# A change to a kernel

A Trainium2 kernel in raw Bass. Each change is traced through the code before it is run; then its result is given, and at the end why.

## The inputs

From the reference program:

~~~python
kernel_name = 'mk_xattn_ffn_d2_seqx_r8_e7f5ba'
~~~

The reference program's inputs, by name, type and shape:

~~~text
x: float32 [16, 128, 256]
ctx_2048: float32 [16, 128, 256]
mask_Bx1x2048_fk1: float32 [16, 1, 256]
L0_xattn_ssm_kernel: float32 [16, 256]
L0_xattn_D: float32 [16]
L0_ffn_gate_w: float32 [1024, 256]
L0_ffn_gate_b: float32 [1024]
L0_ffn_val_w: float32 [1024, 256]
L0_ffn_val_b: float32 [1024]
L0_ffn_out_w: float32 [256, 1024]
L0_ffn_out_b: float32 [256]
L1_xattn_Wq: float32 [128, 128]
L1_xattn_bq: float32 [128]
L1_xattn_Wk: float32 [128, 128]
L1_xattn_bk: float32 [128]
L1_xattn_Wv: float32 [128, 128]
L1_xattn_bv: float32 [128]
L1_ffn_Wc: float32 [512, 256]
L1_ffn_temperature: float32 []
L1_ffn_genes: float32 [512, 32]
L1_ffn_Wd: float32 [256, 32]
L1_ffn_Wu: float32 [256, 32]
L1_ffn_norm_w: float32 [256]
L1_ffn_scale: float32 []
~~~

## The kernel

This version passes the check below. Parts that the changes do not touch are left out, as marked.

~~~python
from contextlib import ExitStack
import concourse.bass as bass
from concourse import mybir
F32 = mybir.dt.float32
BF16 = mybir.dt.bfloat16
U32 = mybir.dt.uint32
ALU = mybir.AluOpType
ACT = mybir.ActivationFunctionType
AX = mybir.AxisListType
P = 128
MAGIC = 12582912.0
LN_EPS = 1e-5
RMS_EPS = 1.1920928955078125e-07
NEG = 1000000.0
GONE = -1.0e30
# ... lines 16 to 26 left out
def build(nc, a, out):
    B, C, L = a["x"].shape
    H, HD = a["ssm"].shape[0], C // a["ssm"].shape[0]
    HID = a["gate_w"].shape[0]
    G, GD = a["genes"].shape
    KL, KH, KG = L // P, HID // P, G // P
    QB, UNITS = B // 4, 4 * H
    NC = 4
    QK_SCALE = 1.0 / float(HD) ** 0.5
    TOEP_AT = (0, 2, 4, 8, 12, 16)
    SEQUENCES = [("x", 0), ("x", 1), ("ctx", 0), ("ctx", 1)] + [(kind, n) for n in range(2, B // 2) for kind in ("x", "ctx")]
    TERM_Q, TERM_K = (0, 0, 0, 1, 1, 2), (0, 1, 2, 0, 1, 0)
    NT = len(TERM_Q)
    GRP, HALF = H // 2, P // 2
    ROWS = HD * NT
    ROW_MASK, ROW_MAX = ROWS, ROWS + NT
# ... lines 43 to 50 left out
    with ExitStack() as ctx:
# ... lines 52 to 55 left out
        pairs = [ctx.enter_context(nc.psum_tensor(f"pair{i}", [P, 1024], F32)) for i in range(2)]
        banks = [pair[:, 512 * i:512 * (i + 1)] for pair in pairs for i in range(2)]
        banks += [ctx.enter_context(nc.psum_tensor(f"bank{i}", [P, 512], F32)) for i in range(4, 8)]
        ident = sb("ident", [P, P])
# ... lines 60 to 65 left out
        wduT = sb("wduT", [P, 2 * L])
# ... lines 67 to 77 left out
        temp_scale = sb("temp_scale", [P, 2])
# ... lines 79 to 89 left out
        mask_rows = sb("mask_rows", [B, L])
        aug = sb("aug", [B, 2, L])
        aug_rest = sb("aug_rest", [B, 2, L])
        aug_parts = sb("aug_parts", [B, 2, 3, L], BF16)
        abs_sum = sb("abs_sum", [P, 3])
        one_rows = sb("one_rows", [3, GRP, L], BF16)
        stat6_all = sb("stat6_all", [P, B, 6])
        mv_all = sb("mv_all", [P, B, 2])
        rstd_all = sb("rstd_all", [P, B])
        shift_all = sb("shift_all", [P, B])
# ... lines 100 to 102 left out
        kv = [sb(f"kv{k}", [P, KL * QB, HD, HD]) for k in range(2)]
        prod = [sb(f"prod{k}", [P, KL * QB, HD, HD]) for k in range(2)]
        neg_magic = sb("neg_magic", [P, 1])
        ones = sb("ones", [P, P])
        ctx_all = sb("ctx_all", [P, B, L])
        x_all = yT[:].rearrange("p q s b c -> p (q s b c)").rearrange("p (b l) -> p b l", l=L)
        spare = {"w_raw": w_raw[:].rearrange("p a n -> p (a n)"), "cT": cT[:].rearrange("p q s b c -> p (q s b c)"),
                 "qT": qT[:].rearrange("p q s b c -> p (q s b c)"), "toep": toep[:].rearrange("p h l -> p (h l)"),
                 "ctx_all": ctx_all[:].rearrange("p b l -> p (b l)"),
                 "w_int0": w_int[0][:].bitcast(F32), "w_int1": w_int[1][:].bitcast(F32), "w_int2": w_int[2][:].bitcast(F32)}
        used = dict.fromkeys(spare, 0)
        def inside(tile, shape, dt=F32):
            n = 1
            for m in shape[1:]:
                n *= m
            words = n if dt == F32 else n // 2
            view = spare[tile][:, used[tile]:used[tile] + words]
            used[tile] += words
            assert used[tile] <= spare[tile].shape[1]
            view = view if dt == F32 else view.bitcast(dt)
            names = "abcd"[:len(shape) - 1]
            if len(names) == 1:
                return view
            return view.rearrange(f"p ({' '.join(names)}) -> p {' '.join(names)}", **dict(zip(names, shape[1:])))
        def ring(n, tile, shape, dt=F32):
            return [inside(tile, shape, dt) for _ in range(n)]
# ... lines 129 to 132 left out
        mask_b = [sb(f"mask_b{k}", [P, L]) for k in range(NC)]
        s6 = [sb(f"s6_{k}", [P, P], BF16) for k in range(2)]
        v_aug = [sb(f"v_aug{k}", [P, KL, H, 32]) for k in range(2)]
        KS = [sb(f"KS{k}", [P, GRP, L], BF16) for k in range(3)]
        mask32_all = sb("mask32_all", [P, B, 32])
        den32 = [sb(f"den32_{k}", [P, 32]) for k in range(2)]
        x1 = ring(2, "ctx_all", [P, L])
        x1b = ring(2, "ctx_all", [P, L])
        xq = ring(2, "ctx_all", [P, L])
        xqT = inside("ctx_all", [P, KL, P], BF16)
        s6T = inside("ctx_all", [P, P], BF16)
# ... lines 144 to 149 stand in the diff
        QS = ring(3, "w_raw", [P, GRP, L], BF16)
        ctx_b += ring(NC - 2, "w_raw", [P, L])
        qk = inside("w_int0", [P, 2, L])
        qk_rest = inside("w_int0", [P, 2, L])
        qk_parts = [inside(f"w_int{k + 1}", [P, 3, 2, L], BF16) for k in range(2)]
        neg_max = inside("w_int1", [P, KL, H])
        nm_rest = inside("w_int1", [P, KL, H])
        nm_parts = inside("w_int1", [P, KL, 2, 3, GRP], BF16)
        nm_rows = inside("w_int2", [P, L], BF16)[0:6 * GRP, :]
        exprT = inside("w_int2", [P, P])
        probs = ring(4, "cT", [P, 2, L * KL])
        o_quad = inside("qT", [P, 4, L])
        o_nat = ring(2, "qT", [P, L])
        o_den = ring(2, "qT", [P, L])
        x3 = ring(3, "qT", [P, L])
        xr = ring(3, "qT", [P, L])
        xrT = inside("qT", [P, KL, P])
        down = inside("qT", [P, L])
        logits = ring(2, "toep", [P, G])
        left = inside("toep", [P, G])
        e_all = inside("toep", [P, G])
        e_left = inside("toep", [P, G])
        w_top = inside("toep", [P, G])
        wT = inside("toep", [P, KG, P])
        dx = inside("toep", [P, L])
        dxu = inside("toep", [P, L])
        res = [sb(f"res{k}", [P, L]) for k in range(2)]
# ... lines 177 to 179 left out
        def s(name):
            if name not in made:
                made[name] = ctx.enter_context(nc.semaphore(name))
            return made[name]
        (MEAN1, VAR1, RSTD1, NM1, MEAN2, VAR2, RSTD2, NM2, MEAN3, VAR3, RSTD3, NM3, QX, SX, SG, KAPPA, QH, RH, SH, SO,
         NB, WS, RS, R0) = range(24)
        def col(b, n, m=1):
            return st[:, b % 2, n:n + m]
        bank16 = [b[:].bitcast(BF16) for b in banks]
        M, SC, O, X5, X6, X7 = pairs[0], pairs[1], banks[4], banks[5], banks[6], banks[7]
# ... lines 190 to 197 stand in the diff
            pe.wait_ge(s("ident_ready"), 1)
            pe.sem_inc(s("ident_ready"), -1)
            def sequence(n):
                kind, at = SEQUENCES[n]
                if kind == "x":
                    pe.wait_ge(s("xn_ready"), at + 1)
                    batches = [x_all[:, 2 * at + b, :] for b in range(2)]
                else:
                    pe.wait_ge(s("mirrored"), at + 1)
                    batches = [res[b][:] for b in range(2)]
                if n >= 2:
                    pe.wait_ge(s(f"seq_T{n % 2}_taken"), n // 2)
                for b in range(2):
                    for sh in range(KL):
                        to = (KL * b + sh) * P
                        mm = pe.transpose(banks[6 + n % 2][:, to:to + P], batches[b][:, sh * P:(sh + 1) * P], ident[:])
                mm.then_inc(s(f"seq_T{n % 2}_ready"), 1)
            def convolve(u):
# ... lines 216 to 220 left out
                bank, n = banks[2 + u % 2], QB * HD * HD
                for lh in range(KL):
                    for sh in range(lh + 1):
                        mm = pe.matmul(bank[:, lh * n:(lh + 1) * n], toep[:, h, (lh - sh) * P:(lh - sh + 1) * P],
                                       rhs[:, sh, :], start=(sh == 0), stop=(sh == lh))
# ... lines 226 to 230 left out
            def weights_T(n):
                pe.wait_ge(s("w_int_ready"), n + 1)
                for half in range(2):
                    if n:
                        pe.wait_ge(s("w_T_taken"), 2 * n + half - 1)
                    for m in range(8):
                        if n < 2:
                            at = (4 * half + m % 4) * L + (m // 4) * P
                        else:
                            at = (m % 2) * HID + (4 * half + m // 2) * P
                        mm = pe.transpose(bank16[half][:, m * P:(m + 1) * P], w_int[n][:, at:at + P], ident16[:])
# ... lines 242 to 245 left out
            def projection_weights(m):
# ... lines 247 to 250 left out
                for n in range(3):
                    pe.transpose(banks[0][:, n * P:(n + 1) * P], small_raw[:, n, :], ident[:])
# ... lines 253 to 270 left out
            for u in range(H):
# ... lines 272 to 274 left out
                if u == GAMMA_AT:
                    pe.wait_ge(s("ones_ready"), 1)
                    pe.wait_ge(s("abs_sum_ready"), 1)
                    pe.matmul(X5[:, 0:3], ones[:], abs_sum[:], start=True, stop=True).then_inc(s("gamma_sum_ready"), 1)
# ... lines 279 to 282 left out
            def take5(*user):
                if turn5:
                    pe.wait_ge(s("x5_free"), len(turn5))
                else:
                    pe.wait_ge(s("gammas_ready"), 1)
                turn5[user] = len(turn5) + 1
            def take6(*user):
                if turn6:
                    pe.wait_ge(s("x6_free"), len(turn6))
                else:
                    pe.wait_ge(s("seq_T0_taken"), B // 2)
                turn6[user] = len(turn6) + 1
            def take7(*user):
                if turn7:
                    pe.wait_ge(s("x7_free"), len(turn7))
                else:
                    pe.wait_ge(s("seq_T1_taken"), B // 2)
                turn7[user] = len(turn7) + 1
            def take_o(*user):
                if turn_o:
                    pe.wait_ge(s("o_free"), len(turn_o))
# ... lines 304 to 325 left out
            def gate(b, half):
# ... lines 327 to 332 left out
                ffn_in(X5, 512 * half).then_inc(s("gate_ready"), 1)
            def value(b, half):
# ... lines 335 to 337 left out
                ffn_in(X6, HID + 512 * half).then_inc(s("value_ready"), 1)
            def transpose_hidden(b):
# ... lines 340 to 343 left out
                for half, bank in enumerate((X5, X6)):
                    pe.wait_ge(s("hq_ready"), 2 * b + half + 1)
                    for m in range(4):
                        n = 4 * half + m
                        mm = pe.transpose(bank[:, m * P:(m + 1) * P], hid[:, n * P:(n + 1) * P], ident[:])
                    mm.then_inc(s("hidT_filled"), 1)
            def ffn_product(b):
# ... lines 351 to 354 left out
                take5("ffn", b)
                for k in range(KH):
                    if k == KH // 2:
                        pe.wait_ge(s("x6_free"), turn6["hid", b])
                    mm = pe.matmul(X5[:, 0:L], hqT[:, k, :], woT[:, k, :], start=(k == 0), stop=(k == KH - 1))
                mm.then_inc(s("ffn_ready"), 1)
            def project_qk(b):
# ... lines 362 to 365 left out
                pe.wait_ge(s(f"ctx{b % NC}_loaded"), 32 * (b // NC + 1))
                pe.wait_ge(s("xn2_ready"), b + 1)
                take6("qk", b)
                pe.matmul(X6[:, L:2 * L], wqkvT[:, 1, :], ctx_b[b % NC], start=True, stop=True)
                pe.matmul(X6[:, 0:L], wqkvT[:, 0, :], xn2, start=True, stop=True).then_inc(s("qk_bank_ready"), 1)
            def project_v(b):
# ... lines 372 to 376 left out
                pe.wait_ge(s(f"ctx{b % NC}_loaded"), 32 * (b // NC + 1))
                take7("v", b)
                pe.matmul(X7[:, 0:KL * C], ones16[:], bv3[:].unsqueeze(1).broadcast_to([P, KL, C]), start=True, stop=False)
                for sh in range(KL):
                    cols = slice(sh * P, (sh + 1) * P)
                    mm = pe.matmul(X7[:, cols], ctx_b[b % NC][:, cols], wqkvT[:, 2, :], start=False, stop=(sh == KL - 1))
                mm.then_inc(s("v_bank_ready"), 1)
            def maxima(b, g):
# ... lines 385 to 390 left out
                if b or g:
                    pe.wait_ge(s("max_free"), GRP * b + g)
                for th in range(KL):
                    for j in range(2):
                        rows, at = tops[j], 2 * L * j + th * L
                        mm = pe.matmul(M[:, at:at + L], QS[b % 3][rows, g, th * P:(th + 1) * P], KS[b % 3][rows, g, :],
                                       start=True, stop=True)
                mm.then_inc(s("max_ready"), 1)
            def scores(b, g):
                if not live(b):
                    return
                if b == 0 and g == 0:
# ... lines 403 to 414 stand in the diff
                if not live(b):
                    return
                if q == 0:
                    pe.wait_ge(s("x7_free"), turn7["v", b])
                pe.wait_ge(s("scores_free"), GRP * b + 2 * q + 2)
                take_o("values", b, q)
                for sh in range(KL):
                    for jj in range(4):
# ... lines 423 to 428 stand in the diff
                pe.wait_ge(s("nm_parts_ready"), b + 1)
                take_o("maxima", b)
                for th in range(KL):
                    at = th * P
                    mm = pe.transpose(bank16[4][0:6 * GRP, at:at + P],
                                      nm_parts[:, th].rearrange("p j n g -> p (j n g)"), ident16[:])
                mm.then_inc(s("nm_T_ready"), 1)
            def transpose_xr(b):
# ... lines 437 to 439 left out
                take7("xr", b)
                for n in range(KL):
                    mm = pe.transpose(X7[:, n * P:(n + 1) * P], xr[b % 3][:, n * P:(n + 1) * P], ident[:])
                mm.then_inc(s("xrT_filled"), 1)
            def logits_product(b):
# ... lines 445 to 447 left out
                for k in range(KL):
                    mm = pe.matmul(X7[:], xrT[:, k, :], wcT[:, k, :], start=(k == 0), stop=(k == KL - 1))
                mm.then_inc(s("logits_filled"), 1)
            def transpose_weights(b):
                if not live(b):
                    return
                pe.wait_ge(s("w_ready"), b + 1)
                take7("weights", b)
                for k in range(KG):
                    mm = pe.transpose(X7[:, k * P:(k + 1) * P], w_top[:, k * P:(k + 1) * P], ident[:])
                mm.then_inc(s("wT_filled"), 1)
            def expressed(b):
                if not live(b):
                    return
                take7("expressed", b)
                for k in range(KG):
                    mm = pe.matmul(X7[GD * k:GD * (k + 1), 0:P], genes[:, k, :], wT[:, k, :], start=True, stop=True)
                mm.then_inc(s("expr_filled"), 1)
            def down_up(b):
# ... lines 467 to 473 stand in the diff
                gate(m - 2, 0)
                logits_product(m - 10)
                maxima(m - 7, 1)
                value(m - 2, 0)
                later_convolve(m - 2, 0)
# ... lines 479 to 495 left out
                values(m - 8, 0)
# ... lines 497 to 500 left out
                values(m - 8, 1)
# ... lines 502 to 504 left out
                down_up(m - 11)
# ... lines 506 to 510 left out
                values(m - 8, 2)
# ... lines 512 to 516 left out
                values(m - 8, 3)
                project_v(m - 6)
            for m in range(18, B + 11):
# ... lines 520 to 534 left out
                scores(m - 8, 2)
                values(m - 8, 0)
                scores(m - 8, 3)
                transpose_xq(m - 1)
                maxima(m - 7, 4)
# ... lines 540 to 545 stand in the diff
                ffn_product(m - 3)
# ... lines 547 to 556 stand in the diff
        def _(sp):
            def load_sequences(q):
                batches = slice(QB * q, QB * (q + 1))
                sp.dma_start(x_all[:, batches, :], a["x"][batches].rearrange("b c l -> c b l")).then_inc(s(f"x_quarter{q}_in"), 16)
                sp.dma_start(ctx_all[:, batches, :], a["ctx"][batches].rearrange("b c l -> c b l")
# ... lines 562 to 587 left out
            for n, b in enumerate((a["gate_b"], a["val_b"])):
# ... lines 589 to 591 left out
            for n, w in enumerate((a["wq"], a["wk"], a["wv"])):
                sp.dma_start(small_raw[:, n, :], w).then_inc(s("small_in"), 16)
            sp.dma_start(wc_raw[:], a["wc"].rearrange("(k p) d -> p k d", p=P)).then_inc(s("small_in"), 16)
            for n, w in enumerate((a["wd"], a["wu"])):
# ... lines 596 to 600 left out
            for n, src in enumerate((a["temperature"], a["scale"])):
                sp.dma_start(temp_scale[:, n:n + 1], bass.AP(src.tensor, 0, [[0, P], [1, 1]])).then_inc(s("small_in"), 16)
            sp.dma_start(out_b[:], bass.AP(a["out_b"].tensor, 0, [[0, P], [1, L]])).then_inc(s("small_in"), 16)
            for n, src in enumerate((a["bq"], a["bk"])):
# ... lines 605 to 607 left out
            for k in range(3):
                for j in range(2):
                    sp.dma_start(KS[k][HALF * j + ROW_MAX:HALF * j + ROW_MAX + 3, :, :], one_rows[:]
# ... lines 611 to 636 left out
            def load_x(b):
                if not live(b):
                    return
                if b >= 2:
                    sp.wait_ge(s("x7_free"), turn7["y", b - 2])
                sp.dma_start(x_b[b % 2][:], a["x"][b]).then_inc(s(f"x_b{b % 2}_loaded"), 16)
            def load_context(b):
                if not live(b):
                    return
                k = b % NC
                if 2 <= b < NC:
                    sp.wait_ge(s("w_int_ready"), 3)
                if b >= NC:
                    sp.wait_ge(s("v_bank_ready"), b - NC + 1)
                    sp.wait_ge(s("x6_free"), turn6["qk", b - NC])
                sp.dma_start(ctx_b[k], a["ctx"][b]).then_inc(s(f"ctx{k}_loaded"), 16)
                sp.dma_start(mask_b[k][:], bass.AP(a["mask"].tensor, b * L, [[0, P], [1, L]])).then_inc(
                    s(f"ctx{k}_loaded"), 16)
            def write_qk_parts(b):
# ... lines 656 to 662 left out
                for run in (3, 2, 1):
                    terms = slice(first, first + run)
                    sp.dma_start(scr_q[k, :, terms, :], qk_parts[k][:, TERM_Q[first], 0:1, :].broadcast_to([P, run, L])
# ... lines 666 to 668 left out
            def load_stacked_qk(b):
# ... lines 670 to 673 left out
                if b >= 3:
                    sp.wait_ge(s("scores_ready"), GRP * (b - 2))
# ... lines 676 to 678 left out
                at = b * (2 * NT * L)
                for j in range(2):
                    rows = slice(HALF * j + ROW_MASK, HALF * j + ROW_MASK + NT)
                    sp.dma_start(QS[n][rows, :, :], bass.AP(scr_mask.tensor, at, [[L, NT], [0, GRP], [1, L]])
                                 ).then_inc(loaded, 16)
                    sp.dma_start(KS[n][rows, :, :], bass.AP(scr_mask.tensor, at + NT * L, [[L, NT], [0, GRP], [1, L]])
# ... lines 685 to 687 left out
                for j in range(2):
                    rows = slice(HALF * j, HALF * j + ROWS)
                    sp.dma_start(QS[n][rows, :, :], scr_q[k].rearrange(stacked, g=GRP, j=2)[j]).then_inc(loaded, 16)
                    sp.dma_start(KS[n][rows, :, :], scr_k[k].rearrange(stacked, g=GRP, j=2)[j]).then_inc(loaded, 16)
            def load_max_rows(b):
                if not live(b):
                    return
                sp.wait_ge(s("o_free"), turn_o["maxima", b])
                for j in range(2):
# ... lines 697 to 703 stand in the diff
                if b >= 2:
                    sp.wait_ge(s(f"o_nat{k}_loaded"), 32 * (b // 2))
                for jj in range(4):
# ... lines 707 to 713 stand in the diff
                if b >= 2:
                    sp.wait_ge(s(f"den{k}_written"), 16 * (b // 2))
                    sp.wait_ge(s("x3_ready"), b - 1)
                at = k * H * (HD + 1) * L + HD * L
                sp.dma_start(den32[k][:], bass.AP(scr_o.tensor, at, [[(HD + 1) * L, H], [32, L // 32], [1, 32]])
# ... lines 719 to 731 stand in the diff
                sp.dma_start(o_den[k], bass.AP(scr_r.tensor, k * H * L, [[L, H], [0, HD], [1, L]])
                             ).then_inc(s(f"o_nat{k}_loaded"), 16)
            def write_result(b):
                if not live(b):
                    return
                sp.wait_ge(s("res_ready"), b + 1)
                sp.dma_start(out[b], res[b % 2][:]).then_inc(s(f"res{b % 2}_out"), 16)
# ... lines 739 to 751 left out
            for m in range(18, B + 14):
# ... lines 753 to 762 left out
            for k in range(2):
                sp.wait_ge(s(f"res{k}_out"), 16 * (B // 2))
        @block.gpsimd
        def _(pool):
            pool.memset(ident[:], 0.0)
# ... lines 768 to 771 left out
            for m in (ident, ident16):
# ... lines 773 to 776 left out
            pool.tensor_tensor(toep_row[:, P:P + 1], toep_row[:, P:P + 1], d_col[:], ALU.add).then_inc(
# ... lines 778 to 783 left out
            def rstd_quarter(q):
                batches = slice(QB * q, QB * (q + 1))
# ... lines 786 to 826 left out
            def products(u):
# ... lines 828 to 834 left out
                pool.tensor_tensor(kv[u % 2][:], ch.unsqueeze(3).broadcast_to(shape), ch.unsqueeze(2).broadcast_to(shape),
                                   ALU.mult).then_inc(s("kv_ready"), 1)
# ... lines 837 to 854 left out
            def normalise(b, src, dst, mean, out_col, scale, add, done):
# ... lines 856 to 860 left out
                pool.tensor_scalar(dst, src, col(b, out_col + 1), col(b, out_col), ALU.add, ALU.mult).then_inc(s(done), 1)
# ... lines 862 to 868 left out
            def add_output_bias(b):
                if not live(b):
                    return
                pool.wait_ge(s("x7_free"), turn7["y", b])
                if b >= 2:
                    pool.wait_ge(s("x5_free"), turn5["ffn", b - 2])
                pool.tensor_tensor(x1b[b % 2], x1[b % 2], out_b[:], ALU.add).then_inc(s("x1b_ready"), 1)
            def quantise_x(b):
# ... lines 877 to 879 left out
                pool.tensor_scalar(xq[b % 2], xq[b % 2], col(b, SX), MAGIC, ALU.mult, ALU.add).then_inc(s("xq_ready"), 1)
            def scale_parts(b):
# ... lines 882 to 888 left out
                pool.tensor_copy(s6[k][:, 0:3], col(b, SX).broadcast_to([P, 3]))
                pool.tensor_scalar(col(b, SG), col(b, QX), gammas[:, 0:1], 0.5, ALU.mult, ALU.mult)
                pool.drain()
                pool.tensor_tensor(col(b, R0), col(b, SX), s6[k][:, 0:1], ALU.subtract)
                pool.tensor_scalar(col(b, KAPPA), col(b, QX), gammas[:, 1:2], col(b, SG), ALU.mult, ALU.mult)
                pool.drain()
                pool.tensor_copy(s6[k][:, 3:5], col(b, R0).broadcast_to([P, 2]))
                pool.drain()
                pool.tensor_tensor(s6[k][:, 5:6], col(b, R0), s6[k][:, 3:4], ALU.subtract).then_inc(s("s6_ready"), 1)
            def gate_times_value(b, half):
# ... lines 899 to 901 left out
                pool.wait_ge(s("x5_free"), turn5["gate", b, half])
                pool.wait_ge(s("x6_free"), turn6["value", b, half])
                pool.tensor_tensor(h, h, val[half], ALU.mult).then_inc(s("hid_ready"), 1)
            def output_scale(b):
# ... lines 906 to 908 left out
                pool.tensor_scalar(col(b, SO), col(b, QH), gammas[:, 2:3], 1.0 / 127.0, ALU.mult, ALU.mult
                                   ).then_inc(s("so_ready"), 1)
            def normalise_x2(b):
# ... lines 912 to 916 left out
                normalise(b, x2[:, b % 6, :], xn2, MEAN2, RSTD2, 1.0, LN_EPS, "xn2_ready")
# ... lines 918 to 925 left out
            def split_maxima(b):
                if not live(b):
                    return
                pool.wait_ge(s("max_free"), GRP * (b + 1))
                if b >= 1:
                    pool.wait_ge(s("nm_T_ready"), b)
# ... lines 932 to 939 stand in the diff
                pool.tensor_tensor(o_nat[k], o_nat[k], o_den[k], ALU.mult)
                pool.drain()
                pool.tensor_tensor(x3[b % 3], x2[:, b % 6, :], o_nat[k], ALU.add).then_inc(s("x3_ready"), 1)
            def normalise_x3(b):
                if not live(b):
                    return
# ... lines 946 to 966 stand in the diff
                    pool.wait_ge(s(f"res{b % 2}_out"), 16 * (b // 2))
                pool.tensor_tensor(res[b % 2][:], dxu, x3[b % 3], ALU.add).then_inc(s("res_ready"), 1)
            for m in range(18):
                final_sum(m - 12)
                later_products(m - 2, 0)
# ... lines 972 to 992 left out
            for m in range(18, B + 12):
                add_output_bias(m - 2)
                scale_parts(m - 1)
                final_sum(m - 12)
                chosen_weights(m - 11)
                gate_times_value(m - 2, 0)
                quantise_x(m - 1)
                output_scale(m - 3)
# ... lines 1001 to 1006 stand in the diff
                split_maxima(m - 7)
                normalise_x2(m - 4)
        @block.scalar
        def _(act):
            def copy_query(n):
# ... lines 1012 to 1019 left out
            def mirror_context(n):
# ... lines 1021 to 1024 left out
                for b in range(2):
                    mm = act.activation(res[b][:].rearrange("p (k l) -> p k l", l=P),
                                        ctx_all[:, 2 * n + b, :].rearrange("p (k l) -> p k l", l=P)[:, :, ::-1], ACT.Copy)
                mm.then_inc(s("mirrored"), 1)
            def normalise_pair(n):
                act.wait_ge(s("shift_ready"), 2 * n // QB)
                for b in (2 * n, 2 * n + 1):
                    mm = act.activation(x_all[:, b, :], x_all[:, b, :], ACT.Identity, scale=rstd_all[:, b:b + 1],
                                        bias=shift_all[:, b:b + 1])
# ... lines 1034 to 1051 left out
            def quantise_weights(n):
                act.activation(w_raw[:, n, :], w_raw[:, n, :], ACT.Copy, scale=inv_gammas[:, n:n + 1], bias=MAGIC)
                act.drain()
                act.activation(w_int[n][:], w_raw[:, n, :], ACT.Sign, bias=neg_magic[:]).then_inc(s("w_int_ready"), 1)
# ... lines 1056 to 1070 left out
            def copy_projection_weights(m):
# ... lines 1072 to 1078 left out
                act.activation(wduT[:], banks[1][:], ACT.Copy).then_inc(s("w_T_taken"), 1)
# ... lines 1080 to 1099 left out
            def copy_xqT(b):
# ... lines 1101 to 1103 left out
                act.activation(xqT.rearrange("p k t -> p (k t)"), X5[:, 0:L], ACT.Copy, bias=-MAGIC)
                act.activation(s6T, bank16[5][:, 2 * L:2 * L + P], ACT.Copy).then_inc(s("x5_free"), 1)
            def tanh_gate(b, half):
# ... lines 1107 to 1109 left out
                act.activation(tanh_g, X5[:], ACT.Tanh, scale=col(b, SG)).then_inc(s("tanh_ready"), 1)
            def copy_value(b, half):
# ... lines 1112 to 1116 left out
                act.activation(val[half], X6[:], ACT.Copy).then_inc(s("x6_free"), 1)
            def quantise_hidden(b):
# ... lines 1119 to 1121 left out
                for half in range(2):
                    cols = slice(512 * half, 512 * (half + 1))
                    act.activation(hid[:, cols], hid[:, cols], ACT.Copy, scale=col(b, SH), bias=MAGIC
                                   ).then_inc(s("hq_ready"), 1)
            def copy_hidden_T(b, half):
                if not live(b):
                    return
                bank, free = ((X5, "x5_free"), (X6, "x6_free"))[half]
                act.wait_ge(s("hidT_filled"), 2 * b + half + 1)
                act.activation(hqT[:, 4 * half:4 * half + 4, :].rearrange("p k t -> p (k t)"), bank[:], ACT.Copy,
                               bias=-MAGIC).then_inc(s(free), 1)
            def value_operand(b):
# ... lines 1134 to 1138 left out
                for k in range(KL):
                    mm = act.activation(v_aug[b % 2][:, k, :, 0:HD], X7[:, k * C:(k + 1) * C].rearrange("p (h d) -> p h d", d=HD),
                                        ACT.Copy, scale=mask_cols[:, k, b:b + 1])
                mm.then_inc(s("x7_free"), 1)
            def copy_max_rows(b):
# ... lines 1144 to 1148 left out
                act.activation(nm_rows, bank16[4][0:6 * GRP, 0:L], ACT.Copy).then_inc(s("o_free"), 1)
            def exps(b, g):
                if not live(b):
                    return
                done = 4 * b + g // 2 - 1
# ... lines 1154 to 1160 stand in the diff
                act.wait_ge(s("o_ready"), 4 * b + q + 1)
                if q == 0 and b >= 1:
                    act.wait_ge(s(f"o{(b - 1) % 2}_written"), 64 * ((b - 1) // 2 + 1))
                act.activation(o_quad[:, q, :], O[:, 0:L], ACT.Copy).then_inc(s("o_free"), 1)
            def copy_xrT(b):
# ... lines 1166 to 1168 left out
                act.activation(xrT.rearrange("p k t -> p (k t)"), X7[:, 0:L], ACT.Copy).then_inc(s("x7_free"), 1)
            def copy_logits(b):
# ... lines 1171 to 1173 left out
                if b >= 2:
                    act.wait_ge(s("best_struck"), 4 * (b - 2) + 1)
                act.activation(logits[b % 2], X7[:], ACT.Copy).then_inc(s("x7_free"), 1)
            def exp_logits(b):
                if not live(b):
                    return
                act.wait_ge(s("nb_ready"), b + 1)
                if b >= 1:
                    act.wait_ge(s("w_ready"), b)
                act.activation(e_all, logits[b % 2], ACT.Exp, bias=col(b, NB), scale=temp_scale[:, 0:1])
# ... lines 1184 to 1191 stand in the diff
                if not live(b):
                    return
                act.wait_ge(s("wT_filled"), b + 1)
                act.activation(wT.rearrange("p k t -> p (k t)"), X7[:], ACT.Copy).then_inc(s("x7_free"), 1)
            def copy_exprT(b):
# ... lines 1197 to 1199 left out
                act.activation(exprT, X7[:, 0:P], ACT.Copy).then_inc(s("x7_free"), 1)
            def tanh_down(b):
                if not live(b):
                    return
                act.wait_ge(s("down_up_filled"), b + 1)
                act.wait_ge(s("rs_ready"), b + 1)
                if b >= 1:
                    act.wait_ge(s("dx_ready"), b)
                act.activation(down, X7[:, 0:L], ACT.Tanh, scale=col(b, RS)).then_inc(s("down_ready"), 1)
# ... lines 1209 to 1241 left out
            for m in range(18, B + 13):
# ... lines 1243 to 1272 left out
        def _(dve):
# ... lines 1274 to 1281 left out
            def copy_sequence(kind, n):
                i = SEQUENCES.index((kind, n))
                to = (qT if kind == "x" else cT)[:, n // 2, :, 2 * n % QB:2 * n % QB + 2, :]
# ... lines 1285 to 1300 left out
            def apply_query(u):
# ... lines 1302 to 1311 left out
                dve.tensor_tensor(prod[u % 2][:], banks[2 + u % 2][:].rearrange("p (r j i) -> p r j i", j=HD, i=HD),
                                  qh.unsqueeze(2).broadcast_to([P, KL * QB, HD, HD]), ALU.mult).then_inc(s("conv_free"), 1)
# ... lines 1314 to 1343 left out
            for k in range(KL):
                up = wdu_raw[:, 1, k].rearrange("p r g -> p (r g)")
# ... lines 1346 to 1356 left out
            def moments_of(b, n, mean, done):
                dve.wait_ge(s(f"st6_{n}_ready"), b + 1)
                dve.bn_aggr(col(b, mean, 2), st6[:, n, :]).then_inc(s(done), 1)
            def first_sum(b):
# ... lines 1361 to 1367 left out
                dve.tensor_tensor(x1[b % 2], X7[:, 0:L], x_b[b % 2][:], ALU.add).then_inc(s("x7_free"), 1)
            def gather_x1(b):
                if not live(b):
                    return
                dve.wait_ge(s("x7_free"), turn7["y", b])
# ... lines 1373 to 1386 left out
            def quantum_x(b):
# ... lines 1388 to 1390 left out
                dve.tensor_scalar(col(b, QX), col(b, QX), 1e-5, 1.0 / 127.0, ALU.max, ALU.mult).then_inc(s("qx_ready"), 1)
            def scale_x(b):
# ... lines 1393 to 1395 left out
                dve.reciprocal(col(b, SX), col(b, QX)).then_inc(s("sx_ready"), 1)
            def open_gate(b, half):
# ... lines 1398 to 1402 left out
                dve.scalar_tensor_tensor(hid[:, 512 * half:512 * (half + 1)], tanh_g, 1.0, X5[:], ALU.add, ALU.mult
                                         ).then_inc(s("x5_free"), 1)
# ... lines 1405 to 1412 left out
            def quantum_hidden(b):
# ... lines 1414 to 1416 left out
                dve.tensor_scalar(col(b, QH), col(b, QH), col(b, KAPPA), 1e-5, ALU.mult, ALU.max).then_inc(s("qh_ready"), 1)
            def inverse_hidden(b):
# ... lines 1419 to 1421 left out
                dve.reciprocal(col(b, RH), col(b, QH)).then_inc(s("rh_ready"), 1)
            def scale_hidden(b):
# ... lines 1424 to 1426 left out
                dve.tensor_scalar(col(b, SH), col(b, RH), col(b, KAPPA), 127.0, ALU.mult, ALU.mult).then_inc(s("sh_ready"), 1)
            def second_sum(b):
# ... lines 1429 to 1433 left out
                if b >= 6:
                    dve.wait_ge(s("x3_ready"), b - 5)
                dve.scalar_tensor_tensor(x2[:, b % 6, :], X5[:, 0:L], col(b, SO), x1b[b % 2], ALU.mult, ALU.add
                                         ).then_inc(s("x5_free"), 1)
            def gather_x2(b):
                if not live(b):
                    return
                dve.wait_ge(s("x5_free"), turn5["ffn", b])
                gather(b, 1, x2[:, b % 6, :], "var2_ready")
# ... lines 1443 to 1448 left out
            def bias_and_mask_qk(b):
                if not live(b):
                    return
                k = b % NC
# ... lines 1453 to 1455 left out
                dve.scalar_tensor_tensor(qk[:, 1, :], X6[:, L:2 * L], bqk[:, 1:2], mask_b[k][:], ALU.add, ALU.mult)
                dve.scalar_tensor_tensor(qk[:, 0, :], X6[:, 0:L], bqk[:, 0:1], mask_b[k][:], ALU.add, ALU.mult
                                         ).then_inc(s("x6_free"), 1)
            def maxima(b, g):
                if not live(b):
                    return
                if g == 0 and b >= 1:
                    dve.wait_ge(s("nm_parts_ready"), b)
                dve.wait_ge(s("max_ready"), GRP * b + g + 1)
                dve.tensor_reduce(neg_max[:, :, 2 * g:2 * g + 2].rearrange("p t j -> p j t"),
# ... lines 1466 to 1484 stand in the diff
                dve.wait_ge(s("x3_ready"), b + 1)
                gather(b, 2, x3[b % 3], "var3_ready")
            def moments_x3(b):
                if not live(b):
                    return
# ... lines 1490 to 1492 left out
            def top_first(b):
                if not live(b):
                    return
                dve.wait_ge(s("x7_free"), turn7["logits", b])
                if b >= 1:
                    dve.wait_ge(s("exs_ready"), b)
                dve.max(best[:, 0:8], logits[b % 2]).then_inc(s("best_found"), 1)
            def top_bias(b):
                if not live(b):
                    return
                dve.wait_ge(s("best_found"), 4 * b + 1)
                dve.tensor_scalar(col(b, NB), best[:, 0:1], temp_scale[:, 0:1], -1.0, ALU.mult, ALU.mult).then_inc(
                    s("nb_ready"), 1)
            def top_strike(b, r):
                if not live(b):
                    return
                dve.wait_ge(s("best_found"), 4 * b + r + 1)
                dve.match_replace(left, best[:, 8 * r:8 * r + 8], logits[b % 2] if r == 0 else left, GONE
                                  ).then_inc(s("best_struck"), 1)
            def top_next(b, r):
                if not live(b):
                    return
                dve.wait_ge(s("best_struck"), 4 * b + r)
                dve.max(best[:, 8 * r:8 * r + 8], left).then_inc(s("best_found"), 1)
            def inverse_weight_sum(b):
                if not live(b):
# ... lines 1519 to 1526 stand in the diff
                    dve.wait_ge(s("res_ready"), b)
                dve.scalar_tensor_tensor(dxu, X7[:, L:2 * L], col(b, RS), dx, ALU.mult, ALU.mult).then_inc(
                    s("x7_free"), 1)
            for m in range(18):
                later_sum(m - 3, 2)
# ... lines 1532 to 1585 left out
            for m in range(18, B + 12):
# ... lines 1587 to 1589 left out
                largest_hidden(m - 3)
                maxima(m - 8, 4)
                top_next(m - 11, 1)
                quantum_hidden(m - 3)
                top_strike(m - 11, 1)
# ... lines 1595 to 1600 stand in the diff
                moments_x3(m - 10)
# ... lines 1602 to 1607 stand in the diff
                largest_x(m - 1)
                top_strike(m - 11, 2)
# ... lines 1610 to 1615 stand in the diff
                maxima(m - 7, 1)
                first_sum(m)
                open_gate(m - 2, 1)
                top_first(m - 10)
                inverse_denominators(m - 9)
# ... lines 1621 to 1625 left out
_IN = dict(x="x", ctx_2048="ctx", mask_Bx1x2048_fk1="mask", L0_xattn_ssm_kernel="ssm", L0_xattn_D="d",
# ... lines 1627 to 1629 left out
           L1_ffn_genes="genes", L1_ffn_Wd="wd", L1_ffn_Wu="wu", L1_ffn_norm_w="norm_w", L1_ffn_scale="scale")
# ... lines 1631 to 1649 left out
~~~

## The check

Each version is built for the chip and then run in the instruction-level simulator with its race detector on. The run must end, and the outputs must be finite and agree with the reference within bounds. A version can fail by a data race, a semaphore race, a deadlock, NaN or inf, wrong values, a read of memory that it has not written, or a refusal by the build. The simulator fills memory that was never written with NaN and refuses most reads of bytes that still belong to an earlier tile.

## Change 1, to the kernel above

~~~diff
--- before.py
+++ after.py
@@ -144,6 +144,7 @@
         xn2 = inside("ctx_all", [P, L])
         hqT = inside("ctx_all", [P, KH, P], BF16)
         x2 = inside("ctx_all", [P, 6, L])
+        selectors = inside("ctx_all", [P, 2, 4 * HD])
         tanh_g = inside("w_raw", [P, 512])
         val = ring(2, "w_raw", [P, 512])
         hid = inside("w_raw", [P, HID])
@@ -190,8 +191,12 @@
         tops = [slice(HALF * j, HALF * j + K_MAX) for j in range(2)]
         stacks = [slice(HALF * j, HALF * j + K_ALL) for j in range(2)]
         turn5, turn6, turn7, turn_o = {}, {}, {}, {}
+        LAST = B - 1
+        sc_banks = (SC, M)
         def live(b):
             return 0 <= b < B
+        def score_bank(b, g):
+            return sc_banks[g % 2] if b == LAST else SC
         block = ctx.enter_context(nc.Block())
         @block.tensor
         def _(pe):
@@ -403,12 +408,14 @@
                     pe.wait_ge(s("conv_free"), UNITS)
                 if g == 0:
                     pe.wait_ge(s(f"max_rows{b % 2}_loaded"), 32 * (b // 2 + 1))
+                if b == LAST:
+                    pe.wait_ge(s("max_free"), GRP * B)
                 if b or g:
-                    pe.wait_ge(s("scores_free"), GRP * b + g)
+                    pe.wait_ge(s("scores_free"), GRP * b + (max(g - 1, 0) if b == LAST else g))
                 for sh in range(KL):
                     for j in range(2):
                         rows, at = stacks[j], 2 * L * j + sh * L
-                        mm = pe.matmul(SC[:, at:at + L], KS[b % 3][rows, g, sh * P:(sh + 1) * P], QS[b % 3][rows, g, :],
+                        mm = pe.matmul(score_bank(b, g)[:, at:at + L], KS[b % 3][rows, g, sh * P:(sh + 1) * P], QS[b % 3][rows, g, :],
                                        start=True, stop=True)
                 mm.then_inc(s("scores_ready"), 1)
             def values(b, q):
@@ -423,6 +430,18 @@
                         mm = pe.matmul(O[32 * jj:32 * jj + 32, 0:L], v_aug[b % 2][:, sh, 4 * q + jj, :],
                                        probs[(2 * q + jj // 2) % 4][:, jj % 2, sh * L:(sh + 1) * L], start=(sh == 0), stop=(sh == 1))
                 mm.then_inc(s("o_ready"), 1)
+            def gather_attention(b, q):
+                if b != LAST:
+                    return
+                if q == 0:
+                    take6("attention", b)
+                    pe.wait_ge(s("selectors_ready"), 2)
+                pe.wait_ge(s("o_free"), turn_o["values", b, q])
+                to = slice(32 * q, 32 * q + 32)
+                pe.matmul(X6[to, L:2 * L], selectors[:, 1], o_quad[:, q, :],
+                          start=True, stop=True)
+                pe.matmul(X6[to, 0:L], selectors[:, 0], o_quad[:, q, :], start=True, stop=True
+                          ).then_inc(s("attention_gathered"), 1)
             def transpose_maxima(b):
                 if not live(b):
                     return
@@ -467,7 +486,12 @@
                 if not live(b):
                     return
                 take7("down_up", b)
-                pe.matmul(X7[:], exprT, wduT[:], start=True, stop=True).then_inc(s("down_up_filled"), 1)
+                if b != LAST:
+                    pe.matmul(X7[:], exprT, wduT[:], start=True, stop=True).then_inc(s("down_up_filled"), 1)
+                    return
+                for half in range(2):
+                    cols = slice(L * half, L * (half + 1))
+                    pe.matmul(X7[:, cols], exprT, wduT[:, cols], start=True, stop=True).then_inc(s("down_up_filled"), 1)
             for m in range(18):
                 maxima(m - 7, 0)
                 transpose_maxima(m - 8)
@@ -540,6 +564,7 @@
                 expressed(m - 11)
                 scores(m - 8, 4)
                 values(m - 8, 1)
+                gather_attention(m - 8, 0)
                 maxima(m - 7, 5)
                 scores(m - 8, 5)
                 down_up(m - 11)
@@ -547,10 +572,13 @@
                 scores(m - 8, 6)
                 maxima(m - 7, 6)
                 values(m - 8, 2)
+                gather_attention(m - 8, 1)
                 scores(m - 8, 7)
                 maxima(m - 7, 7)
                 transpose_xr(m - 9)
                 values(m - 8, 3)
+                gather_attention(m - 8, 2)
+                gather_attention(m - 8, 3)
                 transpose_hidden(m - 2)
                 project_v(m - 6)
         @block.sync
@@ -697,7 +725,7 @@
                     sp.dma_start(QS[b % 3][HALF * j + ROW_MAX:HALF * j + ROW_MAX + 3, :, :],
                                  nm_rows[3 * GRP * j:3 * GRP * (j + 1), :]).then_inc(s(f"max_rows{b % 2}_loaded"), 16)
             def write_attention(b):
-                if not live(b):
+                if not live(b) or b == LAST:
                     return
                 k = b % 2
                 sp.wait_ge(s("o_free"), turn_o["values", b, 3])
@@ -707,7 +735,7 @@
                     sp.dma_start(scr_o[k].rearrange("(q j) d l -> j d q l", j=4)[jj],
                                  o_quad[32 * jj:32 * jj + HD + 1, :, :]).then_inc(s(f"o{k}_written"), 16)
             def load_attention(b):
-                if not live(b):
+                if not live(b) or b == LAST:
                     return
                 k = b % 2
                 sp.wait_ge(s(f"o{k}_written"), 64 * (b // 2 + 1))
@@ -719,13 +747,13 @@
                              ).then_inc(s(f"den{k}_loaded"), 16)
                 sp.dma_start(o_nat[k], scr_o[k, :, 0:HD, :]).then_inc(s(f"o_nat{k}_loaded"), 16)
             def write_inverses(b):
-                if not live(b):
+                if not live(b) or b == LAST:
                     return
                 k = b % 2
                 sp.wait_ge(s("den_ready"), b + 1)
                 sp.dma_start(scr_r[k].rearrange("h (r l) -> (h r) l", l=32), den32[k][:]).then_inc(s(f"den{k}_written"), 16)
             def spread_inverses(b):
-                if not live(b):
+                if not live(b) or b == LAST:
                     return
                 k = b % 2
                 sp.wait_ge(s(f"den{k}_written"), 16 * (b // 2 + 1))
@@ -932,8 +960,15 @@
                 split3(pool, neg_max.rearrange("p t (g j) -> p t j g", j=2),
                        nm_rest.rearrange("p t (g j) -> p t j g", j=2), [nm_parts[:, :, :, n, :] for n in range(3)]
                        ).then_inc(s("nm_parts_ready"), 1)
+            def make_selectors(b):
+                if b != LAST:
+                    return
+                by_head = ident[:].rearrange("p (j e) -> p j e", e=32)
+                for n, rows in enumerate((by_head[:, :, 0:HD], by_head[:, :, HD:HD + 1].broadcast_to([P, 4, HD]))):
+                    pool.tensor_copy(selectors[:, n].rearrange("p (j d) -> p j d", d=HD), rows).then_inc(
+                        s("selectors_ready"), 1)
             def add_attention(b):
-                if not live(b):
+                if not live(b) or b == LAST:
                     return
                 k = b % 2
                 pool.wait_ge(s(f"o_nat{k}_loaded"), 32 * (b // 2 + 1))
@@ -946,21 +981,21 @@
                 pool.wait_ge(s("var3_ready"), b + 1)
                 normalise(b, x3[b % 3], xr[b % 3], MEAN3, RSTD3, 1.0 + RMS_EPS, RMS_EPS * LN_EPS, "xr_ready")
             def chosen_weights(b):
-                if not live(b):
+                if not live(b) or b == LAST:
                     return
                 pool.wait_ge(s("exs_ready"), b + 1)
                 if b >= 1:
                     pool.wait_ge(s("wT_filled"), b)
                 pool.tensor_tensor(w_top, e_all, e_left, ALU.subtract).then_inc(s("w_ready"), 1)
             def down_times_xr(b):
-                if not live(b):
+                if not live(b) or b == LAST:
                     return
                 pool.wait_ge(s("down_ready"), b + 1)
                 if b >= 1:
                     pool.wait_ge(s("x7_free"), turn7["down_up", b - 1])
                 pool.tensor_tensor(dx, down, xr[b % 3], ALU.mult).then_inc(s("dx_ready"), 1)
             def final_sum(b):
-                if not live(b):
+                if not live(b) or b == LAST:
                     return
                 pool.wait_ge(s("x7_free"), turn7["down_up", b])
                 if b >= 2:
@@ -1001,6 +1036,7 @@
                 gate_times_value(m - 2, 1)
                 split_qk(m - 5)
                 add_attention(m - 9)
+                make_selectors(m - 7)
                 normalise_x1(m)
                 down_times_xr(m - 11)
                 normalise_x3(m - 9)
@@ -1154,7 +1190,7 @@
                 act.wait_ge(s("scores_ready"), GRP * b + g + 1)
                 if g % 2 == 0 and done >= 1:
                     act.wait_ge(s("o_ready"), done)
-                act.activation(probs[g % 4].rearrange("p j l -> p (j l)"), SC[:], ACT.Exp).then_inc(s("scores_free"), 1)
+                act.activation(probs[g % 4].rearrange("p j l -> p (j l)"), score_bank(b, g)[:], ACT.Exp).then_inc(s("scores_free"), 1)
             def collect(b, q):
                 if not live(b):
                     return
@@ -1184,8 +1220,11 @@
             def exp_left(b):
                 if not live(b):
                     return
-                act.wait_ge(s("best_struck"), 4 * (b + 1))
-                act.activation(e_left, left, ACT.Exp, bias=col(b, NB), scale=temp_scale[:, 0:1])
+                if b == LAST:
+                    act.wait_ge(s("best_found"), 4 * (b + 1))
+                else:
+                    act.wait_ge(s("best_struck"), 4 * (b + 1))
+                    act.activation(e_left, left, ACT.Exp, bias=col(b, NB), scale=temp_scale[:, 0:1])
                 act.activation(best_e[:], best[:], ACT.Exp, bias=col(b, NB), scale=temp_scale[:, 0:1],
                                accum_out=col(b, WS)).then_inc(s("exs_ready"), 1)
             def copy_wT(b):
@@ -1466,19 +1505,44 @@
                                   M[:].rearrange("p (j t s) -> p j t s", t=KL, s=L), AX.X, ALU.max, negate=True
                                   ).then_inc(s("max_free"), 1)
             def inverse_denominators(b):
-                if not live(b):
+                if not live(b) or b == LAST:
                     return
                 k = b % 2
                 dve.wait_ge(s(f"den{k}_loaded"), 16 * (b // 2 + 1))
                 dve.reciprocal(den32[k][:], den32[k][:]).then_inc(s("den_inverted"), 1)
             def mask_denominators(b):
-                if not live(b):
+                if not live(b) or b == LAST:
                     return
                 k = b % 2
                 if b == 0:
                     dve.wait_ge(s("mask32_in"), 16 * H)
                 dve.wait_ge(s("den_inverted"), b + 1)
                 dve.tensor_tensor(den32[k][:], den32[k][:], mask32_all[:, b, :], ALU.mult).then_inc(s("den_ready"), 1)
+            def attention_masked(b):
+                if b != LAST:
+                    return
+                k = b % 2
+                dve.wait_ge(s("attention_gathered"), 4)
+                dve.wait_ge(s("x3_ready"), b - 1)
+                dve.tensor_tensor(o_nat[k], X6[:, 0:L], mask_b[b % NC][:], ALU.mult).then_inc(s("attention_scaled"), 1)
+            def attention_inverses(b):
+                if b != LAST:
+                    return
+                dve.wait_ge(s("attention_gathered"), 4)
+                dve.wait_ge(s("x3_ready"), b - 1)
+                dve.reciprocal(o_den[b % 2], X6[:, L:2 * L]).then_inc(s("attention_scaled"), 1)
+            def attention_scaled(b):
+                if b != LAST:
+                    return
+                k = b % 2
+                dve.wait_ge(s("attention_scaled"), 2)
+                dve.tensor_tensor(o_nat[k], o_nat[k], o_den[k], ALU.mult).then_inc(s("attention_scaled"), 1)
+            def attention_added(b):
+                if b != LAST:
+                    return
+                dve.wait_ge(s("attention_scaled"), 3)
+                dve.wait_ge(s("res_ready"), b - 2)
+                dve.tensor_tensor(x3[b % 3], x2[:, b % 6, :], o_nat[b % 2], ALU.add).then_inc(s("x3_ready"), 1)
             def gather_x3(b):
                 if not live(b):
                     return
@@ -1519,8 +1583,35 @@
                     return
                 dve.wait_ge(s("exs_ready"), b + 1)
                 dve.reciprocal(col(b, RS), col(b, WS)).then_inc(s("rs_ready"), 1)
+            def choose_last(b):
+                if b != LAST:
+                    return
+                dve.wait_ge(s("exs_ready"), b + 1)
+                dve.wait_ge(s("best_struck"), 4 * (b + 1))
+                dve.wait_ge(s("wT_filled"), b)
+                dve.scalar_tensor_tensor(w_top, left, GONE, e_all, ALU.is_le, ALU.mult).then_inc(s("w_ready"), 1)
+            def up_times_xr(b):
+                if b != LAST:
+                    return
+                dve.wait_ge(s("rs_ready"), b + 1)
+                dve.wait_ge(s("down_up_filled"), b + 2)
+                dve.wait_ge(s("res_ready"), b)
+                dve.scalar_tensor_tensor(dxu, X7[:, L:2 * L], col(b, RS), xr[b % 3], ALU.mult, ALU.mult).then_inc(
+                    s("x7_free"), 1)
+            def times_down(b):
+                if b != LAST:
+                    return
+                dve.wait_ge(s("down_ready"), b + 1)
+                dve.wait_ge(s("x7_free"), turn7["down_up", b])
+                dve.tensor_tensor(dxu, dxu, down, ALU.mult).then_inc(s("dx_ready"), 1)
+            def last_sum(b):
+                if b != LAST:
+                    return
+                dve.wait_ge(s("dx_ready"), b + 1)
+                dve.wait_ge(s(f"res{b % 2}_out"), 16 * (b // 2))
+                dve.tensor_tensor(res[b % 2][:], dxu, x3[b % 3], ALU.add).then_inc(s("res_ready"), 1)
             def down_times_up(b):
-                if not live(b):
+                if not live(b) or b == LAST:
                     return
                 dve.wait_ge(s("dx_ready"), b + 1)
                 if b >= 1:
@@ -1595,6 +1686,10 @@
                 inverse_hidden(m - 3)
                 maxima(m - 8, 5)
                 top_next(m - 11, 2)
+                attention_masked(m - 10)
+                attention_inverses(m - 10)
+                attention_scaled(m - 10)
+                attention_added(m - 10)
                 gather_x3(m - 10)
                 scale_hidden(m - 3)
                 top_bias(m - 11)
@@ -1602,6 +1697,9 @@
                 maxima(m - 8, 6)
                 second_sum(m - 4)
                 down_times_up(m - 12)
+                up_times_xr(m - 12)
+                times_down(m - 12)
+                last_sum(m - 12)
                 maxima(m - 8, 7)
                 gather_x2(m - 4)
                 moments_x2(m - 4)
@@ -1610,6 +1708,7 @@
                 top_next(m - 11, 3)
                 quantum_x(m - 1)
                 top_strike(m - 11, 3)
+                choose_last(m - 11)
                 scale_x(m - 1)
                 maxima(m - 7, 0)
                 open_gate(m - 2, 0)
~~~

### Trace

1. Hunks in order.
 - `selectors` [P,2,4*HD] is added in `ctx_all`.
 - `LAST`, `sc_banks` and `score_bank` are added.
 - `scores` puts odd g of the last batch into M, with changed `scores_free` waits.
 - `gather_attention` is new on PE: X6, `o_quad`, `attention_gathered`.
 - `down_up` of the last batch becomes two matmuls into X7, with two increments.
 - Four SP functions, `add_attention`, `chosen_weights`, `down_times_xr`, `final_sum`, the denominator functions and `down_times_up` skip the last batch.
 - `make_selectors` is new on GpSimd.
 - `exps` reads `score_bank`, and `exp_left` skips `e_left` for the last batch.
 - VectorE gains `attention_*`, `choose_last`, `up_times_xr`, `times_down` and `last_sum`.

2. Shapes. `X7[:]` is 512 wide and `down_up` splits it at L, so L=256 and KL=2. Groups run 0 to 7, so GRP=8, H=16 and HD=8. A convolve bank of KL*QB*64=512 gives QB=4, B=16 and LAST=15.

3. Does `selectors` fit? `ctx_all` holds 16*256=4096 words. The printed users are x1, x1b and xq (1536), xqT 128, s6T 64, xn2 256, hqT 512 and x2 1536, together 4032. `selectors` takes 64, which gives exactly 4096, and `assert used[tile] <= ...` holds. Lines 129 to 132 are left out; nothing printed shows them drawing on this tile.

4. Are the selectors right? `by_head[:, :, 0:HD]` is [P,4,8], with a one at p=32j+d for column 8j+d. The matmul gives row 8j+d = `o_quad[32j+d,q]` at output partition 32q, which is channel 8(4q+j)+d. The second selector repeats row 32j+8, the denominator. K covers pad rows 9 to 31 multiplied by zero; a NaN there would spoil the sum. `v_aug[..., 4*q+jj, :]` is 32 wide, and `collect` already copied all 128 rows of O, but the pad's first write lies in left-out lines. Output starts 0, 32, 64 and 96 are legal column tiles. Two `start=True` matmuls per quadrant clear bits, not data, and nothing accumulates afterwards.

5. Is X6 free for the gather? `take6("attention", 15)` waits for all earlier users. At m=23 later value, hid and qk calls are dead, so no one needs its missing `x6_free`. `o_free >= turn_o["values",15,q]` orders each `collect` before its read. The collect placement in the ACT loop is left out; nothing printed makes it depend on PE work after the gather. `selectors_ready` reaches 2 at GpSimd m=22 without any wait.

6. Scores of batch 15. g=0 waits `max_free>=128`, which `split_maxima(15)` already required before the max rows could exist, so no new cycle arises. g=0 and g=1 wait 120, g=2 waits 121 (exps 0 done, SC free), g=3 waits 122 (M free), g=7 waits 126. `values` still waits 60+... in the form `GRP*b+2q+2`, that is 122 for q=0. M and SC are different banks, so ACT and PE do not meet.

7. Correction to step 6: the "60+" fragment has no meaning; the values waits are 122, 124, 126 and 128, each covering both exps it reads.

8. Attention tail on VectorE, m=25. `attention_gathered>=4` comes after all eight matmuls. `x3_ready>=14` covers the GpSimd read of `o_nat[1]` and `o_den[1]` for batch 13. The multiply waits 2, the add waits 3. `res_ready>=13` frees `x3[0]` from batch 12. Each VectorE op has one PSUM input at most. Mask times numerator divided by denominator is the old value; `mask_b[3]` has no later load.

9. Could the sixteenth `x3_ready`, now from VectorE, meet a wait meant for the fifteenth? `gather_x3(14)` at m=24 waits 15 on the same queue first. The same holds for `dx_ready` through `down_times_up(14)` at m=26, `res_ready` through `up_times_xr`'s wait of 15, and `w_ready` through `wT_filled>=15`.

10. `choose_last`. `(left <= GONE) * e_all` keeps struck entries, as e_all minus exp(-1e30) did. `best_struck>=64` and `exs_ready>=16` come first; ACT's part now needs only `best_found>=64`, issued before on VectorE. Neither waits on the other.

11. The split `down_up(15)`. First matmul: `X7[:, 0:256]`, count 16. Second: `X7[:, 256:512]`, count 17, with no wait between. `tanh_down(15)` waits `s("down_up_filled"), b + 1` = 16, then reads `X7[:, 0:L]`. What stops the second matmul from writing while ACT reads? Its other waits are `rs_ready>=16`, produced on VectorE from the weight sum without touching `down_up`, and `dx_ready>=15`, of the previous batch. None covers the second matmul. Column bytes are disjoint, but X7 is one 2 KiB bank and both use all four quadrants. The Trainium skill's PSUM page says two engines on one bank and quadrant at once raise a collision even at disjoint columns, with no arbitration. The second matmul starts when the first ends, so ACT's release at 16 falls just as that matmul is under way.

12. A second meeting in X7. `up_times_xr(15)` waits `rs_ready` 16, `down_up_filled` 17 and `res_ready` 15, not `down_ready`. It reads `X7[:, L:2 * L]` on VectorE while ACT may still read the other half. The same page counts read against read as a collision. The old `down_times_up` waited `dx_ready`, which follows `down_ready`, so the old pair was ordered.

13. End of batch 15. `times_down` waits `down_ready>=16` and its own `x7_free`; `last_sum` waits `dx_ready>=16`, and `res0/1_out` for `res[1]` 112, seven writes. `write_result(15)` then sees 16. No hang is visible.

14. Weighing. Values, counts and slots close. What remains is the shared bank X7 in steps 11 and 12: PE against ACT on almost every schedule, then ACT against VectorE. Byte ranges do not overlap, so a detector that looks only at bytes would let it through; one that looks at banks meets it at `tanh_down(15)`. The forecast is a data race in the form of a PSUM bank conflict, with moderate confidence.

Verdict before the run: it fails with a data race (chance of passing: 42 in 100).

### Result

The version failed with a data race.

~~~text
PsumBankConflict: PSUM bank conflict (core 0): Activation READ(bank7) and the earlier PE WRITE(bank7) both use PSUM bank 7, partitions 0-31, and nothing orders them: the earlier instruction is PE instruction #2715 and engine Activation is only synchronized with PE instructions through #2714.
Prior Instruction I-3857 :  PE Matmult out=[dt.float32@bank7_set+256:[[512, 128], [1, 256]]] in=[dt.float32@wduT_set+256:[[512, 128], [1, 256]], dt.float32@w_int2_set+896:[[1024, 128], [1, 128]]] start_tensor_calc=True stop_tensor_calc=True tile_size=(128, 128) tile_position=(0, 0)  update:S[down_up_filled]++1
Current Instruction I-7375 : ACT Activation wait:S[dx_ready]>=15 out=[dt.float32@qT_set+3840:[[4096, 128], [1, 256]]] in=[dt.float32@bank7_set:[[512, 128], [1, 256]], 0, dt.float32@st_set+46:[[48, 128], [1, 1]], 0] func=ActivationFunctionType.Tanh  update:S[down_ready]++1
~~~

## Trying a fix

Step 11 already found this fault: PE #2715 is the second half of `down_up(15)`, in bank 7, while `tanh_down(15)` is synchronized only through #2714, count 16. A repair must give that half its own bank; X5 is idle, and `up_times_xr` then meets no ACT read.

~~~diff
--- before.py
+++ after.py
@@ -490,7 +490,8 @@
                     pe.matmul(X7[:], exprT, wduT[:], start=True, stop=True).then_inc(s("down_up_filled"), 1)
                     return
-                for half in range(2):
+                take5("up", b)
+                for half, bank in enumerate((X7, X5)):
                     cols = slice(L * half, L * (half + 1))
-                    pe.matmul(X7[:, cols], exprT, wduT[:, cols], start=True, stop=True).then_inc(s("down_up_filled"), 1)
+                    pe.matmul(bank[:, 0:L], exprT, wduT[:, cols], start=True, stop=True).then_inc(s("down_up_filled"), 1)
             for m in range(18):
                 maxima(m - 7, 0)
@@ -1597,5 +1598,5 @@
                 dve.wait_ge(s("down_up_filled"), b + 2)
                 dve.wait_ge(s("res_ready"), b)
-                dve.scalar_tensor_tensor(dxu, X7[:, L:2 * L], col(b, RS), xr[b % 3], ALU.mult, ALU.mult).then_inc(
+                dve.scalar_tensor_tensor(dxu, X5[:, 0:L], col(b, RS), xr[b % 3], ALU.mult, ALU.mult).then_inc(
                     s("x7_free"), 1)
             def times_down(b):
~~~

ACT now reads X7 while PE writes X5 and VectorE reads X5, so both meetings end. `take5` waits for every earlier X5 user; the last is the feed-forward product of batch 15, released by `second_sum`. No later call takes X5, so no release is missing, and the count of 17 and `x7_free` stay. The new risk is a left-out X5 user; a second fault in the tail could also show. Both weigh lightly. Chance of passing: 88 in 100.

The patched version passed the check.

The run confirms the separate banks in the simulator (the patched version was not run on a chip). The patch cures the fault and keeps the split, with the Tanh read free to overlap the second product; it gives up X5 at the end. A bank of its own is not the only repair, as the try has it with "must": a wait for 17 in `tanh_down(15)`, with `up_times_xr` also ordered after `down_ready`, would end both meetings, but the Tanh could then no longer start on the first half. `up_times_xr` still raises `x7_free` though it now reads X5, so X5's last turn has no release; harmless only because no printed call takes X5 or X7 later.

## Why change 1 failed

The deciding rule is in the Trainium skill's PSUM page: two engines on one bank and quadrant at once collide even at disjoint columns, unarbitrated, and colliding reads mostly return wrong data. A chip could give the Tanh wrong data wherever the two overlap (not run there). Before the change one matmul wrote all of X7 with one increment, so the wait at `b + 1` covered the whole bank.

The trace in hindsight. The forecast was right, and step 11 decided it.

One loose claim there is false: "The second matmul starts when the first ends". The Trainium skill's TensorE page has the next matmul's fill overlap the previous drain, so it starts earlier; the finding stands. Step 10's "Neither waits on the other" is also false as written: `choose_last` waits `exs_ready`, which ACT's `exp_left` raises; there is still no cycle, since `exp_left` needs nothing from `choose_last`.

Step 7 already corrects step 6's "60+". Recounting 4096 words, waits 120 to 126 and 112 for `res1_out` agrees.

Step 12's second fault, VectorE against ACT in X7, was not reached by the run; the patched version lacks it, since `up_times_xr` reads X5. Steps 3, 4 and 5 leaned on left-out lines; the patched version keeps those parts and passes, which settles them in the simulator only.

To carry over. When one PSUM write is split into two increments so a consumer can start on the first half, check whether the halves share a bank and a 32-partition quadrant: unless something else orders the two, a reader on another engine released by the first count can meet the second write there, even at disjoint columns.
